# Quantised FFN: hand-off of the transposed quantised hidden tiles through PSUM, with its semaphore counts

A Trainium2 kernel in raw Bass, reviewed for correctness before it was run.

## The reference

~~~python
import numpy as np
import jax
import jax.numpy as jnp
def _softmax(x, axis=-1):
    return jax.nn.softmax(x, axis=axis)
def _gelu(x):
    return jax.nn.gelu(x, approximate=True)
def _silu(x):
    return jax.nn.silu(x)
def _sigmoid(x):
    return jax.nn.sigmoid(x)
def _layernorm(x, axis=-1, eps=1e-05):
    m = jnp.mean(x, axis=axis, keepdims=True)
    v = jnp.var(x, axis=axis, keepdims=True)
    return (x - m) / jnp.sqrt(v + eps)
def _scatter_add(tgt, idx, src, axis=0):
    return tgt.at[idx].add(src)
def _segment_sum(src, seg, n):
    return jax.ops.segment_sum(src, seg, n)
kernel_name = 'mk_decoder_preln_d1_seqx_r2_029c3d'
def setup_inputs(seed: int=0):
    np.random.seed(seed)
    _w = jnp.asarray
    def _rec_inputs():
        import jax
        import jax.numpy as jnp
        _rk = jax.random.key(seed)
        x = 7.22e-05 + 1 * jax.random.normal(jax.random.fold_in(_rk, 1), (4, 1024, 512), jnp.float32)
        _lenS = 1024 - jax.random.randint(jax.random.fold_in(_rk, 7), (4,), 0, max(1, 1024 // 4) + 1, jnp.int32)
        _lenS2 = 1024 - jax.random.randint(jax.random.fold_in(_rk, 8), (4,), 0, max(1, 1024 // 4) + 1, jnp.int32)
        _ctx_1024P = jax.random.normal(jax.random.fold_in(_rk, 11), (4, 16, 512), jnp.float32)
        _ctx_1024c = jax.random.dirichlet(jax.random.fold_in(_rk, 511), 0.3 * jnp.ones((16,), jnp.float32), (4, 1024))
        _ctx_1024t = jnp.einsum('bsk,bkd->bsd', _ctx_1024c, _ctx_1024P)
        _ctx_1024t = _ctx_1024t * jax.lax.rsqrt(jnp.mean(jnp.square(_ctx_1024t)) + 1e-12) * 0.953939
        ctx_1024 = 4.13588e-05 + 0.999923 * (_ctx_1024t + 0.3 * jax.random.normal(jax.random.fold_in(_rk, 611), (4, 1024, 512), jnp.float32))
        return (x, ctx_1024)
    x, ctx_1024 = _rec_inputs()
    def _L0_attn_setup():
        import jax, jax.numpy as jnp
        import numpy as np
        import math
        def _alibi_slopes(n_heads):
            def pow2(n):
                start = 2 ** (-2 ** (-(math.log2(n) - 3)))
                return [start ** i for i in range(n)]
            if math.log2(n_heads).is_integer():
                slopes = pow2(n_heads)
            else:
                closest = 2 ** math.floor(math.log2(n_heads))
                slopes = pow2(closest) + _alibi_slopes(2 * closest).tolist()[0::2][:n_heads - closest]
            return np.asarray(slopes, dtype=np.float32)
        key = jax.random.key(seed)
        ks = jax.random.split(key, 4)
        B, L, D = (2, 1024, 512)
        s = 1.0 / math.sqrt(D)
        return {'x': jax.random.normal(ks[0], (B, L, D), jnp.float32), 'Wqkv': jax.random.normal(ks[1], (D, 3 * D), jnp.float32) * s, 'bqkv': jnp.zeros((3 * D,), jnp.float32), 'Wout': jax.random.normal(ks[2], (D, D), jnp.float32) * s, 'bout': jnp.zeros((D,), jnp.float32)}
    _L0_attn_all = _L0_attn_setup()
    _L0_attn_in = {k: v for k, v in _L0_attn_all.items() if k in ('Wqkv', 'bqkv', 'Wout', 'bout')}
    del _L0_attn_all
    def _L0_xattn_setup():
        import jax, jax.numpy as jnp
        import numpy as np
        B, T, D, H = (4, 1024, 512, 2048)
        S = 128
        EPS = 1e-05
        def _layer_norm(x, gamma, beta):
            mu = jnp.mean(x, axis=-1, keepdims=True)
            var = jnp.mean(jnp.square(x - mu), axis=-1, keepdims=True)
            return (x - mu) * jax.lax.rsqrt(var + EPS) * gamma + beta
        def _aft_local(emb, wq, bq, wk, bk, wv, bv, wo, bo, pos_bias):
            q = emb @ wq + bq
            k = emb @ wk + bk
            v = emb @ wv + bv
            idx = jnp.arange(T)
            mask = (jnp.abs(idx[:, None] - idx[None, :]) < S).astype(pos_bias.dtype)
            w = pos_bias * mask
            max_k = jnp.max(k, axis=1, keepdims=True)
            max_w = jnp.max(w, axis=1, keepdims=True)
            ek = jnp.exp(k - max_k)
            ew = jnp.exp(w - max_w)
            num = jnp.einsum('tj,bjd->btd', ew, ek * v)
            den = jnp.einsum('tj,bjd->btd', ew, ek)
            y = jax.nn.sigmoid(q) * num / den
            return y @ wo + bo
        key = jax.random.key(seed)
        ks = jax.random.split(key, 16)
        sd = 0.02
        return {'x': jax.random.normal(ks[0], (B, T, D), jnp.float32), 'pos_encod': jax.random.normal(ks[1], (B, T, D), jnp.float32), 'wq': jax.random.normal(ks[2], (D, D), jnp.float32) * sd, 'bq': jnp.zeros((D,), jnp.float32), 'wk': jax.random.normal(ks[3], (D, D), jnp.float32) * sd, 'bk': jnp.zeros((D,), jnp.float32), 'wv': jax.random.normal(ks[4], (D, D), jnp.float32) * sd, 'bv': jnp.zeros((D,), jnp.float32), 'wo': jax.random.normal(ks[5], (D, D), jnp.float32) * sd, 'bo': jnp.zeros((D,), jnp.float32), 'pos_bias': jax.random.normal(ks[6], (T, T), jnp.float32) * sd, 'gamma': jnp.ones((D,), jnp.float32), 'beta': jnp.zeros((D,), jnp.float32), 'w1': jax.random.normal(ks[7], (D, H), jnp.float32) * sd, 'b1': jnp.zeros((H,), jnp.float32), 'w2': jax.random.normal(ks[8], (H, D), jnp.float32) * sd, 'b2': jnp.zeros((D,), jnp.float32)}
    _L0_xattn_all = _L0_xattn_setup()
    _L0_xattn_in = {k: v for k, v in _L0_xattn_all.items() if k in ('wq', 'bq', 'wk', 'bk', 'wv', 'bv', 'wo', 'bo', 'pos_bias', 'gamma', 'beta', 'w1', 'b1', 'w2', 'b2')}
    del _L0_xattn_all
    def _L0_ffn_setup():
        import jax, jax.numpy as jnp
        import numpy as np
        B, S, D_MODEL, D_HIDDEN = (4, 1024, 512, 2048)
        def act_quant(x):
            scale = 127.0 / jnp.clip(jnp.max(jnp.abs(x), axis=-1, keepdims=True), 1e-05)
            return jnp.clip(jnp.round(x * scale), -128, 127) / scale
        def weight_quant(w):
            scale = 1.0 / jnp.clip(jnp.mean(jnp.abs(w)), 1e-05)
            return jnp.clip(jnp.round(w * scale), -1, 1) / scale
        def bit_linear(x, w):
            xq = x + jax.lax.stop_gradient(act_quant(x) - x)
            wq = w + jax.lax.stop_gradient(weight_quant(w) - w)
            return jnp.einsum('bsd,hd->bsh', xq, wq)
        def depthwise_conv1d(x_bcl, w, b):
            y = jax.lax.conv_general_dilated(x_bcl, w, window_strides=(1,), padding=[(1, 1)], dimension_numbers=('NCH', 'OIH', 'NCH'), feature_group_count=x_bcl.shape[1])
            return y + b[None, :, None]
        key = jax.random.key(seed)
        ks = jax.random.split(key, 5)
        lim1 = 1.0 / np.sqrt(D_MODEL)
        lim2 = 1.0 / np.sqrt(D_HIDDEN)
        limc = 1.0 / np.sqrt(3.0)
        return {'x': jax.random.normal(ks[0], (B, S, D_MODEL), dtype=jnp.float32), 'w1': jax.random.uniform(ks[1], (D_HIDDEN, D_MODEL), jnp.float32, -lim1, lim1), 'conv_w': jax.random.uniform(ks[2], (D_HIDDEN, 1, 3), jnp.float32, -limc, limc), 'conv_b': jax.random.uniform(ks[3], (D_HIDDEN,), jnp.float32, -limc, limc), 'w2': jax.random.uniform(ks[4], (D_MODEL, D_HIDDEN), jnp.float32, -lim2, lim2)}
    _L0_ffn_all = _L0_ffn_setup()
    _L0_ffn_in = {k: v for k, v in _L0_ffn_all.items() if k in ('w1', 'conv_w', 'conv_b', 'w2')}
    del _L0_ffn_all
    return {'x': x, 'ctx_1024': ctx_1024, 'L0_attn_Wqkv': _L0_attn_in['Wqkv'], 'L0_attn_bqkv': _L0_attn_in['bqkv'], 'L0_attn_Wout': _L0_attn_in['Wout'], 'L0_attn_bout': _L0_attn_in['bout'], 'L0_xattn_wq': _L0_xattn_in['wq'], 'L0_xattn_bq': _L0_xattn_in['bq'], 'L0_xattn_wk': _L0_xattn_in['wk'], 'L0_xattn_bk': _L0_xattn_in['bk'], 'L0_xattn_wv': _L0_xattn_in['wv'], 'L0_xattn_bv': _L0_xattn_in['bv'], 'L0_xattn_wo': _L0_xattn_in['wo'], 'L0_xattn_bo': _L0_xattn_in['bo'], 'L0_xattn_pos_bias': _L0_xattn_in['pos_bias'], 'L0_xattn_gamma': _L0_xattn_in['gamma'], 'L0_xattn_beta': _L0_xattn_in['beta'], 'L0_xattn_w1': _L0_xattn_in['w1'], 'L0_xattn_b1': _L0_xattn_in['b1'], 'L0_xattn_w2': _L0_xattn_in['w2'], 'L0_xattn_b2': _L0_xattn_in['b2'], 'L0_ffn_w1': _L0_ffn_in['w1'], 'L0_ffn_conv_w': _L0_ffn_in['conv_w'], 'L0_ffn_conv_b': _L0_ffn_in['conv_b'], 'L0_ffn_w2': _L0_ffn_in['w2']}
def reference(x, ctx_1024, L0_attn_Wqkv, L0_attn_bqkv, L0_attn_Wout, L0_attn_bout, L0_xattn_wq, L0_xattn_bq, L0_xattn_wk, L0_xattn_bk, L0_xattn_wv, L0_xattn_bv, L0_xattn_wo, L0_xattn_bo, L0_xattn_pos_bias, L0_xattn_gamma, L0_xattn_beta, L0_xattn_w1, L0_xattn_b1, L0_xattn_w2, L0_xattn_b2, L0_ffn_w1, L0_ffn_conv_w, L0_ffn_conv_b, L0_ffn_w2):
    import jax
    import jax.numpy as jnp
    def _L0_attn_ref(x, Wqkv, bqkv, Wout, bout):
        import jax, jax.numpy as jnp
        import numpy as np
        import math
        def _alibi_slopes(n_heads):
            def pow2(n):
                start = 2 ** (-2 ** (-(math.log2(n) - 3)))
                return [start ** i for i in range(n)]
            if math.log2(n_heads).is_integer():
                slopes = pow2(n_heads)
            else:
                closest = 2 ** math.floor(math.log2(n_heads))
                slopes = pow2(closest) + _alibi_slopes(2 * closest).tolist()[0::2][:n_heads - closest]
            return np.asarray(slopes, dtype=np.float32)
        n_heads = 16
        B, L, D = x.shape
        head_dim = D // n_heads
        qkv = (x @ Wqkv + bqkv).reshape(B, L, 3, n_heads, head_dim)
        q, k, v = (qkv[:, :, 0], qkv[:, :, 1], qkv[:, :, 2])
        scores = jnp.einsum('bqhd,bkhd->bhqk', q, k) / math.sqrt(head_dim)
        pos = jnp.arange(L)
        bias = -jnp.abs(pos[None, :] - pos[:, None]).astype(jnp.float32)
        slopes = jnp.asarray(_alibi_slopes(n_heads))
        scores = scores + slopes[None, :, None, None] * bias[None, None]
        probs = jax.nn.softmax(scores, axis=-1)
        out = jnp.einsum('bhqk,bkhd->bqhd', probs, v).reshape(B, L, D)
        return out @ Wout + bout
    def _L0_xattn_ref(x, pos_encod, wq, bq, wk, bk, wv, bv, wo, bo, pos_bias, gamma, beta, w1, b1, w2, b2):
        import jax, jax.numpy as jnp
        import numpy as np
        B, T, D, H = (4, 1024, 512, 2048)
        S = 128
        EPS = 1e-05
        def _layer_norm(x, gamma, beta):
            mu = jnp.mean(x, axis=-1, keepdims=True)
            var = jnp.mean(jnp.square(x - mu), axis=-1, keepdims=True)
            return (x - mu) * jax.lax.rsqrt(var + EPS) * gamma + beta
        def _aft_local(emb, wq, bq, wk, bk, wv, bv, wo, bo, pos_bias):
            q = emb @ wq + bq
            k = emb @ wk + bk
            v = emb @ wv + bv
            idx = jnp.arange(T)
            mask = (jnp.abs(idx[:, None] - idx[None, :]) < S).astype(pos_bias.dtype)
            w = pos_bias * mask
            max_k = jnp.max(k, axis=1, keepdims=True)
            max_w = jnp.max(w, axis=1, keepdims=True)
            ek = jnp.exp(k - max_k)
            ew = jnp.exp(w - max_w)
            num = jnp.einsum('tj,bjd->btd', ew, ek * v)
            den = jnp.einsum('tj,bjd->btd', ew, ek)
            y = jax.nn.sigmoid(q) * num / den
            return y @ wo + bo
        emb = x + pos_encod
        attn = _aft_local(emb, wq, bq, wk, bk, wv, bv, wo, bo, pos_bias)
        a = _layer_norm(attn + emb, gamma, beta)
        ff = jax.nn.relu(a @ w1 + b1) @ w2 + b2
        return _layer_norm(ff + a, gamma, beta)
    def _L0_ffn_ref(x, w1, conv_w, conv_b, w2):
        import jax, jax.numpy as jnp
        import numpy as np
        B, S, D_MODEL, D_HIDDEN = (4, 1024, 512, 2048)
        def act_quant(x):
            scale = 127.0 / jnp.clip(jnp.max(jnp.abs(x), axis=-1, keepdims=True), 1e-05)
            return jnp.clip(jnp.round(x * scale), -128, 127) / scale
        def weight_quant(w):
            scale = 1.0 / jnp.clip(jnp.mean(jnp.abs(w)), 1e-05)
            return jnp.clip(jnp.round(w * scale), -1, 1) / scale
        def bit_linear(x, w):
            xq = x + jax.lax.stop_gradient(act_quant(x) - x)
            wq = w + jax.lax.stop_gradient(weight_quant(w) - w)
            return jnp.einsum('bsd,hd->bsh', xq, wq)
        def depthwise_conv1d(x_bcl, w, b):
            y = jax.lax.conv_general_dilated(x_bcl, w, window_strides=(1,), padding=[(1, 1)], dimension_numbers=('NCH', 'OIH', 'NCH'), feature_group_count=x_bcl.shape[1])
            return y + b[None, :, None]
        h = bit_linear(x, w1)
        h = depthwise_conv1d(h.transpose(0, 2, 1), conv_w, conv_b)
        h = h.transpose(0, 2, 1)
        h = jax.nn.silu(h)
        return bit_linear(h, w2)
    x = x + _L0_attn_ref(_layernorm(x, axis=-1), L0_attn_Wqkv, L0_attn_bqkv, L0_attn_Wout, L0_attn_bout)
    x = x + _L0_xattn_ref(_layernorm(x, axis=-1), ctx_1024, L0_xattn_wq, L0_xattn_bq, L0_xattn_wk, L0_xattn_bk, L0_xattn_wv, L0_xattn_bv, L0_xattn_wo, L0_xattn_bo, L0_xattn_pos_bias, L0_xattn_gamma, L0_xattn_beta, L0_xattn_w1, L0_xattn_b1, L0_xattn_w2, L0_xattn_b2)
    x = x + _L0_ffn_ref(_layernorm(x, axis=-1), L0_ffn_w1, L0_ffn_conv_w, L0_ffn_conv_b, L0_ffn_w2)
    return x
_drawn_inputs = setup_inputs
def setup_inputs(seed=0):
    import zlib
    import numpy as np
    out = dict(_drawn_inputs(seed))
    spreads = {'L0_attn_bqkv': (0.0, 0.1),
     'L0_attn_bout': (0.0, 0.1),
     'L0_xattn_bq': (0.0, 2.0),
     'L0_xattn_bk': (0.0, 2.0),
     'L0_xattn_bv': (0.0, 0.8),
     'L0_xattn_bo': (0.0, 0.1),
     'L0_xattn_gamma': (1.0, 0.2),
     'L0_xattn_beta': (0.0, 0.1),
     'L0_xattn_b1': (0.0, 0.284),
     'L0_xattn_b2': (0.0, 0.1)}
    factors = {'L0_xattn_wq': 8.0, 'L0_xattn_wk': 8.0, 'L0_xattn_pos_bias': 200.0}
    for name, (base, spread) in spreads.items():
        noise = np.random.default_rng([zlib.crc32(name.encode()), seed]).standard_normal(out[name].shape)
        drawn = base * np.exp(spread * noise) if base else spread * noise
        out[name] = jnp.asarray(drawn.astype(out[name].dtype))
    for name, factor in factors.items():
        out[name] = (out[name] * factor).astype(out[name].dtype)
    return out
~~~

## The kernel before

This version failed with a data race:

~~~text
PsumBankConflict: PSUM bank conflict (core 0): PE WRITE(quantised_ffn_turned) and the earlier Activation READ(quantised_ffn_turned) both use PSUM bank 6, partitions 0-31, and nothing orders them: the earlier instruction is Activation instruction #2249 and engine PE is only synchronized with Activation instructions through #2243. Two engines may not access one 2048-byte PSUM bank within the same 32-partition quadrant at the same time, reads included and whether or not their bytes overlap (here partitions 0-127 on Activation and 0-127 on PE): the bank is one single-ported RAM per partition and the hardware does not arbitrate. On trn2 the NEFF runs to completion and NRT reports TRAINIUM_NC_ERROR_TYPE_PSUM_COLLISION (NRT_EXEC_COMPLETED_WITH_ERR, code 1004), a colliding read can return corrupted data and a colliding Activation or DVE write is mostly dropped; measured for every pairing of a PE write, an Activation read or write and a DVE read or write in one block, clean across quadrants and across banks. Order the two with a semaphore wait, or put them on different banks. (neuron-cc's scheduler fences such pairs, in a pass concourse does not run; Tile serializes the accesses to each PSUM bank.)
Prior Instruction I-24421 : ACT TensorCopy wait:S[quantised_ffn_hq_turned]>=1 out=[dt.bfloat16@quantised_ffn_hqT_set:[[4096, 128], [1, 512]]] in=[dt.bfloat16@quantised_ffn_turned_set:[[1024, 128], [1, 512]]]  update:S[quantised_ffn_hqT_ready]++1
[cut]
~~~

Parts that the change does not touch are left out, as marked.

~~~python
import math
from contextlib import ExitStack
import concourse.bass as bass
from concourse import mybir
F32 = mybir.dt.float32
F32R = mybir.dt.float32r
BF16 = mybir.dt.bfloat16
I32 = mybir.dt.int32
ALU = mybir.AluOpType
ACT = mybir.ActivationFunctionType
AX = mybir.AxisListType
P = 128
B, T, D = 4, 1024, 512
HEADS, DH = 16, 32
HID = 2048
N = B * T
KB = D // P
TB = T // P
HALF = 512
HT = HALF // P
EPS = 1e-5
RSQRT_SEED = float(0x5F3759DF)
def memory(nc, ctx, stage):
    def sb(name, shape, dt=F32):
        return ctx.enter_context(nc.sbuf_tensor(f"{stage}_{name}", shape, dt))
    def ps(name, shape, dt=F32):
        return ctx.enter_context(nc.psum_tensor(f"{stage}_{name}", shape, dt))
# ... lines 28 to 32 left out
    def sem(name):
        semaphores.append(nc.alloc_semaphore(f"{stage}_{name}"))
# ... lines 35 to 66 left out
RSQRT_STEPS = 14
def project_qkv(nc, x, Wqkv, bqkv, ffn_w1, ffn_w2, qk_parts, v_rows, w1T_parts, w2T_parts, w_mean):
    SCALE = DH ** -0.5
    W3 = 3 * D
    QF = 2 * KB
    PER_HALF = QF + HT
    ACC, RING = 4, 4
    LATE = QF - 2
    STEPS = 2 * HT + RSQRT_STEPS
    ROUND = 1.5 * 2.0 ** 23
    FLOOR = 1e-5
    WC = HID
    FIRST_GROUP = 2
    with ExitStack() as ctx:
# ... lines 81 to 150 left out
        with nc.Block() as block:
# ... lines 152 to 183 left out
            def _(pool):
# ... lines 185 to 194 left out
                pool.wait_ge(ident_step, 2)
                pool.tensor_copy(ident16[:, :], ident[:, :]).then_inc(wq_const, 1)
                def load_for_sum(k):
                    m, q = k % 2, k // 2
# ... lines 199 to 295 left out
            def _(act):
                def round_x(n, h):
                    for c in range(KB):
                        act.wait_ge(turned_ready, n * KB + c + 1)
                        act.copy(xT_hi[:, h, c], turned[:, c % 2]).then_inc(xhi_ready, 1)
                def sum_group(k):
                    m, q = k % 2, k // 2
# ... lines 303 to 308 left out
                def copy_group(n, m):
                    g = group_of(n)
                    past(act, wq_stored[m], g * 16)
                    for j in range(2):
                        act.wait_ge(wq_turned_ready, 4 * g + 2 * m + j + 1)
                        act.copy(wq_T[:, m, j * 2 * D:(j + 1) * 2 * D], wq_turned[:, j].bitcast(BF16)).then_inc(wq_copied, 1)
                def pair(b, last, weights):
                    for h in range(2):
# ... lines 317 to 320 left out
                        for f in range(QF):
# ... lines 322 to 324 left out
                            past(act, qk_stored[f % RING], (n * (QF // RING) + f // RING) * 16)
                            act.copy(qk_out[:, f % RING, 0], qk_full[:, f % RING]).then_inc(qk_hi_ready, 1)
                            if weights == "sum" and f % 2 == 1 and not (h == 0 and f == 1):
                                sum_group(4 * h + f // 2 - 1)
# ... lines 329 to 335 left out
                def round_w(c):
                    act.wait_ge(w_loaded[c], 16)
                    act.copy(w_hi[:, c], w_raw[:, c]).then_inc(w_hi_ready, 1)
                for c in range(KB - 1):
                    round_w(c)
# ... lines 341 to 431 left out
def attend(nc, qk_parts, v_rows, o_parts):
    GH = P // DH
    QG = 2 * P
    JT = QG // P
    G = T // QG
    NG = HEADS // GH
    SLOPE = 2.0 ** -(2.0 ** -(math.log2(HEADS) - 3))
    PER_GROUP = GH * JT
    UNITS = G * PER_GROUP
    TURNS = B * HEADS // GH
    STACK = 3 * DH
    SPAN = 2 * T - P
    HB = TB // 2
    BIG = 3.0e38
    with ExitStack() as ctx:
# ... lines 447 to 509 left out
        with nc.Block() as block:
# ... lines 511 to 568 left out
            def _(pe):
# ... lines 570 to 592 left out
                def times_v(turn, qg, c):
                    group = turn * G + qg - 1
                    if c == 0:
                        for x in range(2):
                            pe.wait_ge(copied[x], (group + 1) * PER_GROUP)
                        if not (isinstance(group, int) and group == 0):
                            pe.wait_ge(out_ready, group)
                    if qg == 1:
                        pe.wait_ge(v_loaded[c], (turn + 1) * 16)
# ... lines 602 to 634 left out
            def _(act):
                def exp(turn, i):
# ... lines 637 to 643 left out
                    act.activation(probs[:, i % 2], scores[:, i % 2], ACT.Exp, bias=neg_max[:, i % 4:i % 4 + 1],
                                   scale=-1.0, accum_out=den[:, qg % 2, j, h:h + 1]).then_inc(probs_ready, 1)
                def copy(turn, i, x):
                    qg, h, j = split(i)
                    act.wait_ge(turned_ready[x], turn * UNITS + i + 1)
                    if i % PER_GROUP == 0 and exists(turn, qg, 2):
                        act.wait_ge(pv_step, (turn * G + qg - 1) * TB)
                    act.copy(probsT[:, qg % 2, x * HB:(x + 1) * HB, h, j * P:(j + 1) * P], turned[:, x]).then_inc(copied[x], 1)
                def round_out(turn, qg):
                    group = turn * G + qg - 2
                    act.wait_ge(out_ready, group + 1)
                    if not (isinstance(group, int) and group == 0):
                        act.wait_ge(out_stored, group * 16)
                    act.copy(out_parts[:, 0], out_full[:, :]).then_inc(out_hi_ready, 1)
                def store_out(turn, qg):
                    group = turn * G + qg - 2
# ... lines 660 to 663 left out
                def copy_den(turn, qg):
                    act.wait_ge(den_turned_ready, turn * G + qg)
                    act.copy(rdenT[:, :], den_turned[:, 0:QG]).then_inc(rdenT_ready, 1)
                def before(turn, i):
                    qg, k = i // PER_GROUP, i % PER_GROUP
# ... lines 669 to 693 left out
            def _(dve):
# ... lines 695 to 697 left out
                def maximum(turn, i):
# ... lines 699 to 705 left out
                    dve.tensor_tensor_reduce(scores[:, i % 2], scores[:, i % 2], bias_table[:, h, at:at + T], -1.0, BIG,
                                             ALU.add, ALU.min, neg_max[:, i % 4:i % 4 + 1]).then_inc(max_ready, 1)
                def copy(turn, i):
                    qg, h, j = split(i)
                    dve.wait_ge(turned_ready[1], turn * UNITS + i + 1)
                    if i % PER_GROUP == 0 and exists(turn, qg, 2):
                        dve.wait_ge(pv_step, (turn * G + qg - 1) * TB)
                    dve.tensor_copy(probsT[:, qg % 2, HB:TB, h, j * P:(j + 1) * P], turned[:, 1]).then_inc(copied[1], 1)
                def before(turn, i):
                    qg, k = i // PER_GROUP, i % PER_GROUP
                    if k == 0 and exists(turn, qg, 2):
# ... lines 717 to 720 left out
                        dve.wait_ge(pv_step, (group + 1) * TB)
                        dve.tensor_tensor(out_full[:, :], out_acc[:, 0:QG], rdenT[:, :], ALU.mult).then_inc(out_ready, 1)
                    if k == 1 and exists(turn, qg, 1):
                        group = turn * G + qg - 1
# ... lines 725 to 745 left out
def mix_in(nc, x, ctx_rows, o_parts, Wout, bout, wq, bq, wk, bk, wv, bv, bo, x1_rows, emb_rows, expq_rows, ek_cols, ekv_cols, sum_cols, pos_bias, ewT_parts, e0_rows):
    STEPS = 2 * HT + RSQRT_STEPS
    NH = 2 * B
    ADJ = 3
    GROUP = 32
    STACK = 3 * GROUP
    assert NH == TB
    with ExitStack() as ctx:
        sb, ps, sem = memory(nc, ctx, "mix_in")
        NAMES = ("out", "k", "v", "q")
        SOURCES = dict(out=Wout, k=wk, v=wv, q=wq)
# ... lines 757 to 840 left out
        with nc.Block() as block:
# ... lines 842 to 1027 left out
            def _(act):
                def round_w(i, m):
                    act.wait_ge(w_loaded[i % 2], (i // 2 + 1) * 16)
                    act.copy(w_hi[m][:, :, :], w_raw[:, i % 2]).then_inc(w_hi_ready, 1)
                for i in range(3):
                    round_w(i, NAMES[i])
                act.wait_ge(biases_loaded, 5 * 16)
                def round_emb(n, h):
                    for c in range(KB):
                        act.wait_ge(turned_ready, n * KB + c + 1)
                        act.copy(eT_hi[:, c], turned[:, c % 2]).then_inc(ehi_ready, 1)
                def step(n, h, more, b):
                    for tile, bias, ready, read, stored in ((kT, bias_k, k_ready, k_read, ek_stored),
# ... lines 1041 to 1067 left out
                    past(act, ew_stored[n % 2], n // 2 * 32)
                    act.copy(ewT_hi[:, n % 2], band_turned[:, 0:ADJ * P]).then_inc(ew_hi_ready, 1)
                    act.copy(e0_stack[:, n * P:(n + 1) * P], band_turned[0:STACK, ADJ * P:]).then_inc(ew_hi_ready, 1)
                round_emb(0, 0)
                round_w(3, NAMES[3])
                steps(act, step)
            @block.vector
            def _(dve):
# ... lines 1076 to 1080 left out
                def residual_norm(n):
                    s0 = n * STEPS
                    past(dve, x1_stored, n * 16)
                    for t in range(HT):
                        i = n * HT + t
                        dve.wait_ge(x_biased, i + 1)
                        dve.wait_ge(out_ready, i + 1)
                        dve.tensor_tensor(x1[:, t], acc[:, t], x_in[:, t], ALU.add).then_inc(out_read, 1)
                        dve.wait_ge(out_read, i + 1)
# ... lines 1090 to 1156 left out
def mix_out(nc, ewT_parts, e0_rows, wo, gamma, beta, emb_rows, expq_rows, ek_cols, ekv_cols, sum_cols, a_rows):
    ADJ = 3
    GROUP = 32
    STACK = 3 * GROUP
    CR = 4
    KINDS = ("den", "num", "out")
    ACC, LAG = 4, 2
    AHEAD = 2
    STEPS = 2 * HT + RSQRT_STEPS
    with ExitStack() as ctx:
# ... lines 1167 to 1239 left out
        with nc.Block() as block:
# ... lines 1241 to 1340 left out
            def _(pe):
# ... lines 1342 to 1382 left out
                def free_bank(b, s, kind):
# ... lines 1384 to 1388 left out
                    past(pe, read[before], b * TB + step - (LAG if before == "out" else 0) + 1)
                    return acc[:, at % ACC]
                def out_product(b, s):
                    t = s - LAG
# ... lines 1393 to 1425 left out
            def _(act):
                def round_e(b, t, i):
                    act.wait_ge(e_turned, (b * TB + t) * 2 + i + 1)
                    past(act, ready["num"], (b - 1) * TB + min(t + 2, TB))
                    past(act, e_lo_ready, (b * TB + t) * 2 + i - 1)
                    act.copy(e_full[:, i], turned[:, 1]).then_inc(e_full_ready, 1)
                    act.copy(e_hi[:, t, i], turned[:, 1]).then_inc(e_hi_ready, 1)
                def round_sums(b):
                    for i in range(2):
                        act.wait_ge(sums_turned, b * 2 + i + 1)
                        past(act, ready["num"], b * TB)
                        act.copy(sums[:, i], sum_acc[0:STACK, i]).then_inc(sums_hi, 1)
                def round_y(b, t):
                    i = b * TB + t
                    act.wait_ge(y_turned, i + 1)
                    past(act, ready["out"], i - 1)
                    act.copy(yT_hi[:, t % 2], turned[:, 0]).then_inc(y_hi_ready, 1)
                def body(b, first, more):
                    for s in range(TB):
# ... lines 1445 to 1450 left out
                        if first and s == 0:
                            act.wait_ge(loaded, 16)
                            act.copy(w_hi[:, :, :], w_raw).then_inc(w_hi_ready, 1)
                        if more and s == TB - 1:
                            round_sums(b + 1)
# ... lines 1456 to 1463 left out
            def _(dve):
# ... lines 1465 to 1469 left out
                def split_y(b, t):
                    dve.wait_ge(y_hi_ready, b * TB + t + 1)
                    dve.tensor_tensor(yT_lo[:, t % 2], turned[:, 0], yT_hi[:, t % 2].bitcast(F32), ALU.subtract).then_inc(y_lo_ready, 1)
                def divide(b, t):
                    i = b * TB + t
# ... lines 1475 to 1536 left out
def cross_ffn(nc, w1, b1, w2, b2, gamma, beta, a_rows, x1_rows, w_mean, x2_rows, xq_parts, x_units):
    STEPS = 2 * HT + RSQRT_STEPS
    NH = 2 * B
    HB = HID // P
    LAG = 2
    RING = 2
    CHUNKS = HB // 4
    W = HID // CHUNKS
    ROUND = 1.5 * 2.0 ** 23
    LIMIT, FLOOR = 127.0, 1e-5
    XSTEPS = 2 * HT + RSQRT_STEPS
    X_STEPS = 6
    FACTORS_AT, FIRST_X = 4, 6
    with ExitStack() as ctx:
        sb, ps, sem = memory(nc, ctx, "cross_ffn")
        w1_hi = sb("w1_hi", [P, KB, HID], F32R)
        w1_lo = sb("w1_lo", [P, KB, HID], F32R)
# ... lines 1554 to 1573 left out
        nt_square = sb("nt_square", [P, HT])
        ident16 = sb("ident16", [P, P], BF16)
        x_stats = sb("x_stats", [P, HT, 6])
        x_moments = sb("x_moments", [P, HT, 2])
# ... lines 1578 to 1584 left out
        xqT = sb("xqT", [P, 2, D], BF16)
        turned = ps("turned", [P, 2, HALF])
        h_acc = ps("h_acc", [P, 2, HALF])
        out_acc = ps("out_acc", [P, HT, D])
        w_loaded = [sem(f"w_loaded{i}") for i in range(2)]
        rows_loaded = sem("rows_loaded")
# ... lines 1591 to 1600 left out
        h_used = sem("h_used")
        out_ready, out_read = sem("out_ready"), sem("out_read")
        stat_step = sem("stat_step")
        wait_taken = sem("wait_taken")
# ... lines 1605 to 1626 left out
        with nc.Block() as block:
# ... lines 1628 to 1670 left out
            def _(pool):
# ... lines 1672 to 1676 left out
                pool.wait_ge(ident_step, 2)
                pool.tensor_copy(ident16[:, :], ident[:, :]).then_inc(ident16_ready, 1)
                pool.wait_ge(rows_loaded, 4 * 16)
                def step(n, h, more, b):
# ... lines 1681 to 1688 left out
            def _(pe):
                pe.wait_ge(ident_step, 2)
                def turn(n, h, b, blocks):
                    pe.wait_ge(a_loaded[h], (b + 1) * 16)
                    past(pe, xqT_ready, (n - 1) * HT)
                    for c in blocks:
                        pe.wait_ge(alo_ready, n * KB + c + 1)
                        for t in range(HT):
                            last = pe.transpose(turned[:, c % 2, t * P:(t + 1) * P], a_in[:, h, t, c * P:(c + 1) * P], ident[:, :])
                        last.then_inc(turned_ready, 1)
                def w1_product(n, j):
# ... lines 1700 to 1710 left out
                def w2_product(n, j):
# ... lines 1712 to 1714 left out
                    for t in range(HT):
# ... lines 1716 to 1721 left out
                        if j == HB - 1:
                            last.then_inc(out_ready, 1)
                    if j < HB - 1:
                        last.then_inc(h_used, 1)
                def turn_x(n, t):
                    i = n * HT + t
                    pe.wait_ge(xq_ready, i + 1)
                    past(pe, xqT_ready, i - 1)
                    bank = turned[:, t % 2].bitcast(BF16)
                    for c in range(KB):
                        last = pe.transpose(bank[:, c * P:(c + 1) * P], xq[:, t % 2, c * P:(c + 1) * P], ident16[:, :])
                    last.then_inc(xq_turned, 1)
                def step(n, h, more, b):
# ... lines 1735 to 1749 left out
            def _(act):
                def round_w(k):
                    for i, (hi, _, raw) in enumerate(chunk(k)):
                        act.wait_ge(w_loaded[i], (k + 1) * 16)
                        act.copy(hi, raw).then_inc(w_hi_ready, 1)
                def round_a(n):
                    for c in range(KB):
                        act.wait_ge(turned_ready, n * KB + c + 1)
                        if c == 0:
                            past(act, h_ready, n * HB)
                        act.copy(aT_hi[:, c], turned[:, c % 2]).then_inc(ahi_ready, 1)
                def ring_free(n, j):
                    if j == RING - 1:
                        past(act, out_ready, n * HT)
                    elif j >= RING:
                        act.wait_ge(h_used, n * (HB - 1) + j - RING + 1)
                    else:
                        past(act, h_used, (n - 1) * (HB - 1) + HB + j - RING + 1)
                def copy_x(n, t):
                    i = n * HT + t
                    act.wait_ge(xq_turned, i + 1)
                    past(act, xqT_stored[t % 2], (n * (HT // 2) + t // 2) * 16)
                    act.copy(xqT[:, t % 2], turned[:, t % 2].bitcast(BF16)[:, 0:D]).then_inc(xqT_ready, 1)
                def step(n, h, more, b):
                    for j in range(HB):
# ... lines 1775 to 1781 left out
                        ring_free(n, j)
                        act.copy(h_hi[:, j % RING], hidden[:, j % 2]).then_inc(hhi_ready, 1)
                        if isinstance(n, int) and n == 0 and j % (HB // CHUNKS) == 0 and j // (HB // CHUNKS) + 1 < CHUNKS:
                            round_w(j // (HB // CHUNKS) + 1)
# ... lines 1786 to 1794 left out
            def _(dve):
# ... lines 1796 to 1801 left out
                def split_a(n):
                    for c in range(KB):
                        dve.wait_ge(ahi_ready, n * KB + c + 1)
                        dve.tensor_tensor(aT_lo[:, c], turned[:, c % 2], aT_hi[:, c].bitcast(F32), ALU.subtract).then_inc(alo_ready, 1)
                def residual(n, h):
                    past(dve, stored, n * 16)
                    for t in range(HT):
                        i = n * HT + t
                        dve.wait_ge(a_biased, i + 1)
                        dve.wait_ge(out_ready, i + 1)
                        dve.tensor_tensor(z[:, t], out_acc[:, t], a_in[:, h, t], ALU.add).then_inc(out_read, 1)
                def norm(n):
# ... lines 1814 to 1888 left out
def quantised_ffn(nc, w1T_parts, conv_w, conv_b, w2T_parts, w_mean, x2_rows, xq_parts, x_units, out_rows):
    HB = HID // P
    ROUND = 1.5 * 2.0 ** 23
    LIMIT, FLOOR = 127.0, 1e-5
    CR = 3
    SHARE = 4
    UNITS = 2 * B
    TILES = N // P
    H_STEPS = 5
    with ExitStack() as ctx:
        sb, ps, sem = memory(nc, ctx, "quantised_ffn")
        w1T = sb("w1T", [P, KB, HID], BF16)
        w2T = sb("w2T", [P, HB, D], BF16)
        h = sb("h", [P, 2, HB, HALF])
        ident = sb("ident", [P, P])
        ident16 = sb("ident16", [P, P], BF16)
        round_up = sb("round_up", [P, 1])
        round_down = sb("round_down", [P, 1])
        taps = sb("taps", [P, HB, 3])
        conv_bias = sb("conv_bias", [P, HB])
        xqT = sb("xqT", [P, 2, TB, D], BF16)
        unit_row = sb("unit_row", [P, 2, T])
        edges = sb("edges", [P, HB, 2])
        y = sb("y", [P, 2, 2, HALF + 2])
        conv = sb("conv", [P, CR, HALF])
        right_tap = sb("right_tap", [P, 2, HALF])
        bank_max = sb("bank_max", [P, 2, 4])
        h_max = sb("h_max", [P, 2])
        h_inverse = sb("h_inverse", [P, 2])
        h_scale = sb("h_scale", [P, 2])
        h_unit = sb("h_unit", [P, 4])
        h_rounded = sb("h_rounded", [P, 4, D])
        hq = sb("hq", [P, 2, HID], BF16)
        hqT = sb("hqT", [P, 2, HID], BF16)
        x2_in = sb("x2_in", [P, 4, D])
        out = sb("out", [P, 2, D])
        acc = ps("acc", [P, 2, HALF])
        big = ps("big", [P, 4, D])
        turned = ps("turned", [P, 2, D], BF16)
        out_acc = ps("out_acc", [P, D])
        w_loaded = [sem(f"w_loaded{i}") for i in range(2)]
        small_loaded = sem("small_loaded")
        const_step = sem("const_step")
        ident_step = sem("ident_step")
        xq_loaded = [sem(f"xq_loaded{i}") for i in range(2)]
        unit_loaded = [sem(f"unit_loaded{i}") for i in range(2)]
        edges_ready, edges_done = sem("edges_ready"), sem("edges_done")
        h_ready, y_edged, y_ready = sem("h_ready"), sem("y_edged"), sem("y_ready")
        centre_ready = {"act": sem("centre_by_act"), "dve": sem("centre_by_dve")}
        right_ready = sem("right_ready")
        left_added, right_added = sem("left_added"), sem("right_added")
        silu_done = sem("silu_done")
        h_turned, h_maxed, h_step = sem("h_turned"), sem("h_maxed"), sem("h_step")
        h_rounded_up, hq_ready = sem("h_rounded_up"), sem("hq_ready")
        hq_turned, hqT_ready = sem("hq_turned"), sem("hqT_ready")
        out_ready, out_done = sem("out_ready"), sem("out_done")
        x2_loaded = [sem(f"x2_loaded{i}") for i in range(4)]
        stored = [sem(f"stored{i}") for i in range(2)]
        def by_dve(f):
            return f % SHARE == SHARE - 1
        def wait_centre(engine, i):
            past(engine, centre_ready["dve"], (i + 1) // SHARE)
            past(engine, centre_ready["act"], i + 1 - (i + 1) // SHARE)
        def slots(work, turn):
            for u in range(UNITS + 1):
                for f in range(HB):
                    if u < UNITS:
                        work(u, f)
                    turn(u, f)
            for f in range(4):
                turn(UNITS + 1, f)
        def tile_at(u, f, back):
            j = (u - 1) * HT + f // 4 - back
            return j if 0 <= j < TILES else None
        with nc.Block() as block:
# ... lines 1964 to 1987 left out
                    sp.dma_start(tile_of(out_rows, j), out[:, j % 2]).then_inc(stored[j % 2], 16)
                load_x(0)
                sp.dma_start(w1T[:, :, :], w1T_parts.rearrange("k p n -> p k n")).then_inc(w_loaded[0], 16)
                load_x(1)
                sp.dma_start(w2T[:, :, :], w2T_parts.rearrange("f p n -> p f n")).then_inc(w_loaded[1], 16)
                slots(work, turn)
                for i in range(2):
                    sp.wait_ge(stored[i], TILES // 2 * 16)
            @block.gpsimd
            def _(pool):
                with nc.allow_non_contiguous_dma(reason="small convolution weights"):
                    pool.dma_start(taps[:, :, :], conv_w.rearrange("(c p) a k -> p c (a k)", p=P)).then_inc(small_loaded, 16)
                    pool.dma_start(conv_bias[:, :], columns(conv_b, 0, HID)).then_inc(small_loaded, 16)
                pool.memset(round_up[:, :], ROUND).then_inc(const_step, 1)
                pool.memset(round_down[:, :], -ROUND).then_inc(const_step, 1)
                for s in range(2):
                    pool.memset(y[:, 0, s, 0:1], 0.0).then_inc(const_step, 1)
                    pool.memset(y[:, 1, s, HALF + 1:], 0.0).then_inc(const_step, 1)
                identity(pool, ident[:, :], ident_step)
                pool.wait_ge(ident_step, 2)
                pool.tensor_copy(ident16[:, :], ident[:, :]).then_inc(ident_step, 1)
                pool.wait_ge(small_loaded, 32)
                pool.wait_ge(const_step, 6)
                pool.sem_inc(const_step, 1)
                def work(u, f):
                    i = u * HB + f
                    pool.wait_ge(right_ready, i + 1)
                    pool.wait_ge(left_added, i + 1)
                    pool.tensor_tensor(conv[:, i % CR], conv[:, i % CR], right_tap[:, i % 2], ALU.add).then_inc(right_added, 1)
                def round_h(j, groups):
                    for g in groups:
                        pool.wait_ge(h_rounded_up, j * 4 + g + 1)
                        if g == 0:
                            past(pool, hq_turned, 4 * (j - 1))
                        pool.tensor_tensor(hq[:, j % 2, g * D:(g + 1) * D], h_rounded[:, g], round_down[:, :].to_broadcast([P, D]),
                                           ALU.add).then_inc(hq_ready, 1)
                def turn(u, f):
                    j = tile_at(u, f, 1)
                    if j is not None and f % 4 in (0, 1):
                        round_h(j, range(2 * (f % 4), 2 * (f % 4) + 2))
                slots(work, turn)
            @block.tensor
            def _(pe):
                pe.wait_ge(const_step, 7)
                pe.wait_ge(ident_step, 3)
                def edge_products(b):
                    pe.wait_ge(xq_loaded[b % 2], (b // 2 + 1) * 16)
                    past(pe, y_ready, 2 * b * HB - 1)
                    rows = xqT[:, b % 2, HT - 1:HT + 1, :]
                    for f in range(HB):
                        for k, col in ((0, P - 1), (1, 0)):
                            for c in range(KB):
                                last = pe.matmul(acc[:, 0, 2 * f + k:2 * f + k + 1], w1T[:, c, f * P:(f + 1) * P],
                                                 xqT[:, b % 2, HT - 1 + k, c * P + col:c * P + col + 1], start=c == 0, stop=c == KB - 1)
                    last.then_inc(edges_ready, 1)
                def work(u, f):
                    i, b, s = u * HB + f, u // 2, u % 2
                    if f == 0 and s == 0:
                        pe.wait_ge(edges_done, b + 1)
                    past(pe, y_ready, i - 1)
                    for c in range(KB):
                        last = pe.matmul(acc[:, i % 2], w1T[:, c, f * P:(f + 1) * P], xqT[:, b % 2, s * HT:(s + 1) * HT, c * P:(c + 1) * P],
                                         start=c == 0, stop=c == KB - 1)
                    last.then_inc(h_ready, 1)
                def turn_h(j, groups):
                    u, t = j // HT, j % HT
                    for g in groups:
                        if t == 0:
                            pe.wait_ge(silu_done, u * HB + 4 * (g + 1))
                        past(pe, h_rounded_up, (j - 1) * 4 + g + 1)
                        for k in range(4):
                            last = pe.transpose(big[:, g, k * P:(k + 1) * P], h[:, u % 2, g * 4 + k, t * P:(t + 1) * P], ident[:, :])
                        last.then_inc(h_turned, 1)
                def turn_hq(j, groups):
                    for g in groups:
                        pe.wait_ge(hq_ready, j * 4 + g + 1)
                        past(pe, hqT_ready, j * 4 + g - 1)
                        for k in range(4):
                            at = (g * 4 + k) * P
                            last = pe.transpose(turned[:, g % 2, k * P:(k + 1) * P], hq[:, j % 2, at:at + P], ident16[:, :])
                        last.then_inc(hq_turned, 1)
                def w2_product(j, blocks):
                    if blocks[0] == 0:
                        past(pe, out_done, j)
                    for f in blocks:
                        if f % 4 == 0:
                            pe.wait_ge(hqT_ready, j * 4 + f // 4 + 1)
                        last = pe.matmul(out_acc[:, :], hqT[:, j % 2, f * P:(f + 1) * P], w2T[:, f], start=f == 0, stop=f == HB - 1)
                    if blocks[-1] == HB - 1:
                        last.then_inc(out_ready, 1)
                def turn(u, f):
                    r = f % 4
                    here, last, before = (tile_at(u, f, back) for back in range(3))
                    if r == 0 and before is not None:
                        w2_product(before, range(HB // 2, HB))
                    if r in (1, 2):
                        groups = range(2 * (r - 1), 2 * r)
                        if here is not None:
                            turn_h(here, groups)
                        if last is not None:
                            turn_hq(last, groups)
                    if r == 3 and last is not None:
                        w2_product(last, range(HB // 2))
                    if f == HB - 1 and u % 2 == 1 and u < UNITS - 1:
                        edge_products(u // 2 + 1)
                pe.wait_ge(w_loaded[0], 16)
                edge_products(0)
                pe.wait_ge(w_loaded[1], 16)
                slots(work, turn)
            @block.scalar
            def _(act):
                act.wait_ge(const_step, 7)
                def silu(i):
                    act.wait_ge(right_added, i + 1)
                    u, f = i // HB, i % HB
                    if f == 0:
                        past(act, h_turned, (u - 1) * HT * 4)
                    act.activation(h[:, u % 2, f], conv[:, i % CR], ACT.Silu).then_inc(silu_done, 1)
                def work(u, f):
                    i, s = u * HB + f, u % 2
                    act.wait_ge(y_ready, i + 1)
                    if not by_dve(i):
                        past(act, silu_done, i - CR + 1)
                        act.activation(conv[:, i % CR], y[:, s, i % 2, 1:HALF + 1], ACT.Identity, bias=conv_bias[:, f:f + 1],
                                       scale=taps[:, f, 1:2]).then_inc(centre_ready["act"], 1)
                    past(act, right_added, i - 1)
                    act.wait_ge(y_edged, i + 1)
                    act.activation(right_tap[:, i % 2], y[:, s, i % 2, 2:HALF + 2], ACT.Identity, scale=taps[:, f, 2:3])\
                        .then_inc(right_ready, 1)
                    if i >= 2:
                        silu(i - 2)
                def round_h_up(j):
                    act.wait_ge(h_step, (j + 1) * H_STEPS)
                    for g in range(4):
                        past(act, hq_ready, (j - 1) * 4 + g + 1)
                        act.activation(h_rounded[:, g], big[:, g], ACT.Identity, bias=round_up[:, :], scale=h_scale[:, j % 2:j % 2 + 1])\
                            .then_inc(h_rounded_up, 1)
                def copy_hq(j, groups):
                    for g in groups:
                        act.wait_ge(hq_turned, j * 4 + g + 1)
                        if g == 0:
                            past(act, out_ready, j - 1)
                        act.copy(hqT[:, j % 2, g * D:(g + 1) * D], turned[:, g % 2]).then_inc(hqT_ready, 1)
                def turn(u, f):
                    r = f % 4
                    if u == UNITS and f == 0:
                        silu(UNITS * HB - 2)
                        silu(UNITS * HB - 1)
                    last = tile_at(u, f, 1)
                    if r == 0 and last is not None:
                        round_h_up(last)
                    if r in (1, 2) and last is not None:
                        copy_hq(last, range(2 * (r - 1), 2 * r))
                slots(work, turn)
            @block.vector
            def _(dve):
                def find_edges(b):
                    dve.wait_ge(edges_ready, b + 1)
                    dve.wait_ge(unit_loaded[b % 2], (b // 2 + 1) * 16)
                    past(dve, y_edged, 2 * b * HB)
                    dve.tensor_tensor(edges[:, :, :], acc[:, 0, 0:2 * HB].rearrange("p (f k) -> p f k", k=2),
                                      unit_row[:, b % 2, HALF - 1:HALF + 1].unsqueeze(1).to_broadcast([P, HB, 2]), ALU.mult)\
                        .then_inc(edges_done, 1)
                def dequantise(i):
                    u, f = i // HB, i % HB
                    b, s = u // 2, u % 2
                    wait_centre(dve, i - 2)
                    past(dve, right_ready, i - 1)
                    past(dve, left_added, i - 1)
                    dve.wait_ge(edges_done, b + 1)
                    edge = slice(HALF + 1, HALF + 2) if s == 0 else slice(0, 1)
                    dve.tensor_copy(y[:, s, i % 2, edge], edges[:, f, 1 - s:2 - s]).then_inc(y_edged, 1)
                    dve.wait_ge(h_ready, i + 1)
                    dve.tensor_tensor(y[:, s, i % 2, 1:HALF + 1], acc[:, i % 2], unit_row[:, b % 2, s * HALF:(s + 1) * HALF], ALU.mult)\
                        .then_inc(y_ready, 1)
                def centre(i):
# ... lines 2164 to 2168 left out
                def add_left(i):
# ... lines 2170 to 2173 left out
                    dve.scalar_tensor_tensor(out=conv[:, i % CR], in0=y[:, u % 2, i % 2, 0:HALF], scalar=taps[:, f, 0:1], in1=conv[:, i % CR],
                                             op0=ALU.mult, op1=ALU.add).then_inc(left_added, 1)
                def find_max(j, groups):
                    for g in groups:
                        dve.wait_ge(h_turned, j * 4 + g + 1)
                        if g == 0:
# ... lines 2180 to 2196 left out
                def finish(j):
                    dve.wait_ge(x2_loaded[j % 4], (j // 4 + 1) * 16)
                    past(dve, stored[j % 2], j // 2 * 16)
                    dve.wait_ge(out_ready, j + 1)
                    dve.scalar_tensor_tensor(out=out[:, j % 2], in0=out_acc[:, :], scalar=h_unit[:, j % 4:j % 4 + 1], in1=x2_in[:, j % 4],
                                             op0=ALU.mult, op1=ALU.add).then_inc(out_done, 1)
# ... lines 2203 to 2226 left out
def decoder_layer(nc, x, ctx_1024, attn_Wqkv, attn_bqkv, attn_Wout, attn_bout, wq, bq, wk, bk, wv, bv, wo, bo, pos_bias,
                  gamma, beta, xw1, xb1, xw2, xb2, w1, conv_w, conv_b, w2, out):
    def dram(name, shape, dt=F32):
        return nc.dram_tensor(name, shape, dt, kind="Internal").ap()
# ... lines 2231 to 2242 left out
    with ExitStack() as ctx:
        w_mean = ctx.enter_context(nc.sbuf_tensor("w_mean", [P, 2], F32))[:, :]
# ... lines 2245 to 2251 left out
INPUTS = ["x", "ctx_1024", "L0_attn_Wqkv", "L0_attn_bqkv", "L0_attn_Wout", "L0_attn_bout",
# ... lines 2253 to 2256 left out
def kernel(**inputs):
# ... lines 2258 to 2262 left out
    for name in INPUTS:
        arrays[name] = np.ascontiguousarray(inputs[name])
        tensors.append(nc.dram_tensor(name, list(arrays[name].shape), mybir.dt.from_np(arrays[name].dtype), kind="ExternalInput").ap())
    out = nc.dram_tensor("out", [B, T, D], F32, kind="ExternalOutput").ap()
# ... lines 2267 to 2270 left out
~~~

## The change

The stage transposes each quantised hidden tile on the tensor engine into a bf16 PSUM tile, which the scalar engine copies to `hqT` for the second matmul. Both halves of that PSUM tile share one 2 KiB bank, so the change treats the whole bank as one buffer. The tensor engine fills it with two groups (eight 128-column transposes), signals once, and waits for one 1024-column copy before refilling it. The counts on `hq_turned` and `hqT_ready` drop from four to two per tile, and every wait on them is rescaled.

~~~diff
--- before.py
+++ after.py
@@ -1923,9 +1923,9 @@
         x2_in = sb("x2_in", [P, 4, D])
         out = sb("out", [P, 2, D])
         acc = ps("acc", [P, 2, HALF])
         big = ps("big", [P, 4, D])
-        turned = ps("turned", [P, 2, D], BF16)
+        turned = ps("turned", [P, 2 * D], BF16)
         out_acc = ps("out_acc", [P, D])
         w_loaded = [sem(f"w_loaded{i}") for i in range(2)]
         small_loaded = sem("small_loaded")
         const_step = sem("const_step")
@@ -2017,9 +2017,9 @@
                 def round_h(j, groups):
                     for g in groups:
                         pool.wait_ge(h_rounded_up, j * 4 + g + 1)
                         if g == 0:
-                            past(pool, hq_turned, 4 * (j - 1))
+                            past(pool, hq_turned, 2 * (j - 1))
                         pool.tensor_tensor(hq[:, j % 2, g * D:(g + 1) * D], h_rounded[:, g], round_down[:, :].to_broadcast([P, D]),
                                            ALU.add).then_inc(hq_ready, 1)
                 def turn(u, f):
                     j = tile_at(u, f, 1)
@@ -2058,21 +2058,21 @@
                         for k in range(4):
                             last = pe.transpose(big[:, g, k * P:(k + 1) * P], h[:, u % 2, g * 4 + k, t * P:(t + 1) * P], ident[:, :])
                         last.then_inc(h_turned, 1)
                 def turn_hq(j, groups):
+                    past(pe, hqT_ready, j * 2 + groups[0] // 2)
                     for g in groups:
                         pe.wait_ge(hq_ready, j * 4 + g + 1)
-                        past(pe, hqT_ready, j * 4 + g - 1)
                         for k in range(4):
                             at = (g * 4 + k) * P
-                            last = pe.transpose(turned[:, g % 2, k * P:(k + 1) * P], hq[:, j % 2, at:at + P], ident16[:, :])
-                        last.then_inc(hq_turned, 1)
+                            last = pe.transpose(turned[:, (g % 2 * 4 + k) * P:(g % 2 * 4 + k + 1) * P], hq[:, j % 2, at:at + P], ident16[:, :])
+                    last.then_inc(hq_turned, 1)
                 def w2_product(j, blocks):
                     if blocks[0] == 0:
                         past(pe, out_done, j)
                     for f in blocks:
-                        if f % 4 == 0:
-                            pe.wait_ge(hqT_ready, j * 4 + f // 4 + 1)
+                        if f % 8 == 0:
+                            pe.wait_ge(hqT_ready, j * 2 + f // 8 + 1)
                         last = pe.matmul(out_acc[:, :], hqT[:, j % 2, f * P:(f + 1) * P], w2T[:, f], start=f == 0, stop=f == HB - 1)
                     if blocks[-1] == HB - 1:
                         last.then_inc(out_ready, 1)
                 def turn(u, f):
@@ -2122,13 +2122,13 @@
                         past(act, hq_ready, (j - 1) * 4 + g + 1)
                         act.activation(h_rounded[:, g], big[:, g], ACT.Identity, bias=round_up[:, :], scale=h_scale[:, j % 2:j % 2 + 1])\
                             .then_inc(h_rounded_up, 1)
                 def copy_hq(j, groups):
-                    for g in groups:
-                        act.wait_ge(hq_turned, j * 4 + g + 1)
-                        if g == 0:
-                            past(act, out_ready, j - 1)
-                        act.copy(hqT[:, j % 2, g * D:(g + 1) * D], turned[:, g % 2]).then_inc(hqT_ready, 1)
+                    s = groups[0] // 2
+                    act.wait_ge(hq_turned, j * 2 + s + 1)
+                    if s == 0:
+                        past(act, out_ready, j - 1)
+                    act.copy(hqT[:, j % 2, s * 2 * D:(s + 1) * 2 * D], turned[:, :]).then_inc(hqT_ready, 1)
                 def turn(u, f):
                     r = f % 4
                     if u == UNITS and f == 0:
                         silu(UNITS * HB - 2)
~~~

## The check

The check is the build for the chip, then a run in the instruction-level simulator with its race detector on. The run must end, and the outputs must be finite and agree with the reference within bounds. The ways it can end:

A. it passes
B. a data race: two accesses to the same memory (SBUF, PSUM or DRAM) that nothing orders, a PSUM bank conflict among them
C. a semaphore race: a wait that different increments can meet, or an increment or clear that is not ordered with a wait and can change what the wait sees
D. deadlock or hang: instructions wait on each other for ever, whether the build finds the cycle, the simulator stops, or the run times out
E. NaN or inf turns up in an output or on the way
F. wrong values: finite, but they differ from the reference by more than the check allows
G. a read of memory that was never written or still holds another tile's data, or an access out of bounds
H. the build refuses the kernel: no space, an operand or instruction that the hardware rules do not allow, or a check of the builder such as low-precision accumulation
I. the chip stops the program with an error

## The review, before the run

**Bank 6, `turned`.** It is 1024 bf16 = 2048 bytes, one bank. With `acc` (2), `big` (4) and `out_acc` (1), all eight banks are used. Let m = 2j+s number the fills.
- PE waits `past(pe, hqT_ready, j * 2 + groups[0] // 2)`, which is m copies, before fill m.
- ACT waits `hq_turned >= j * 2 + s + 1`, which is m+1 fills.

PE writes and ACT reads now alternate strictly, so the reported conflict is closed. Columns `(g % 2 * 4 + k) * P` cover 0..1023 once each. The copy's destination `s * 2 * D:(s + 1) * 2 * D` matches.

**Rescaled waits.**
- Pool refills `hq[j % 2]` after `hq_turned >= 2*(j-1)`, so tiles 0..j-2 are turned. Correct.
- `w2_product` waits at f=0 for 2j+1 and at f=8 for 2j+2. Correct.
- `hqT[j % 2]` is rewritten after `out_ready >= j-1`, when tile j-2 has been consumed. Correct.

Each of the two semaphores has one incrementing engine, so no ambiguous wait is visible.

**Other banks.**
- `big[g]`: PE waits for `h_rounded_up` of the previous tile. ACT waited for all of that tile's `h_step`, which follows the DVE maximum.
- `acc`: guarded by `y_ready` at i-1 and by `edges_done`.
- `out_acc`: guarded by `out_done` and `out_ready`.

**Order within a tile slot.** Let q = (u-1)*4 + f//4. In slot q:
- r=0: ACT rounds tile q-1.
- r=0,1: Pool finishes rounding tile q-1.
- r=1,2: PE turns tile q-1 and ACT copies it.
- r=3: PE issues the first half of `w2_product(q-1)`.
- r=0 of slot q+1: PE issues the second half of that product.

The r=2 fill waits for the r=1 copy, which needs only PE work already issued. The pairing makes no cycle in steady state.

**Numerics and dtypes.** Quantised integers up to 127 are exact in bf16. The bf16 transposes keep their dtype and write even, aligned runs. No new unwritten read is visible.

**The drain, which deserves the least trust.** `TILES` = 4096/128 = 32, `UNITS` = 8 and `HT` = 4. Tile j is `here` at q=j, `last` at q=j+1 and `before` at q=j+2, so tile 31 must reach q=33.

The main loop ends at u=8, f=15, which is q=31. The tail is `for f in range(4): turn(UNITS + 1, f)`. There `tile_at(9, f, back)` is 32 - back for all four values of f, so only q=32 is visited.

In that tail PE does the following:
- f=0: `before` = 30, so the second half of tile 30.
- f=1,2: `turn_hq(31, ...)`.
- f=3: `w2_product(31, range(HB // 2))`, blocks 0..7 only.

Blocks 8..15 of tile 31 require r=0 with `before` = 31, which is u=9, f=4. That trip does not exist, and the PE body ends at `slots(work, turn)` with nothing after it. Only the second half executes `last.then_inc(out_ready, 1)`, so `out_ready` stops at 31.

`finish(31)` would wait in `dve.wait_ge(out_ready, j + 1)` for 32. If the omitted DVE code never calls `finish(31)`, tile 31 is not stored. SP's closing `sp.wait_ge(stored[i], TILES // 2 * 16)` then needs 256 on `stored[1]`, while odd tiles 1..29 give 15 × 16 = 240. Both branches wait for ever.

The earlier run stopped at the first tile's PSUM conflict, so the tail was never exercised. The change does not touch it.

**Remaining doubt.** The SP and DVE bodies are partly omitted. A race there could be reported before the end of the stage, but the visible guards give no sign of one.

A 3%, B 5%, C 1%, D 86%, E 1%, F 2%, G 1%, H 1%, I 0%.

Forecast: D.

## The result

The version deadlocked.

~~~text
DeadlockException: Deadlock detected!
simulate(): machine quiescent with 5 timeline(s) still parked — deadlock:
  core 0 I-28053: parked on SemWait { wait: SyncWait { sync_type: semaphore, id: 134, ant_name: Some("quantised_ffn_stored1"), wait_mode: sem_ge_imm, wait_value: Some(256), wait_reg: None }, receive_overhead_ns: 0 }
  core 0 I-28059: parked on SemWait { wait: SyncWait { sync_type: semaphore, id: 97, ant_name: Some("barrier_Pool_Activation_PE_DVE_SP_release"), wait_mode: sem_ge_imm, wait_value: Some(1), wait_reg: None }, receive_overhead_ns: 4 }
  core 0 I-28061: parked on SemWait { wait: SyncWait { sync_type: semaphore, id: 97, ant_name: Some("barrier_Pool_Activation_PE_DVE_SP_release"), wait_mode: sem_ge_imm, wait_value: Some(1), wait_reg: None }, receive_overhead_ns: 12 }
  core 0 I-28063: parked on SemWait { wait: SyncWait { sync_type: semaphore, id: 97, ant_name: Some("barrier_Pool_Activation_PE_DVE_SP_release"), wait_mode: sem_ge_imm, wait_value: Some(1), wait_reg: None }, receive_overhead_ns: 11 }
  core 0 I-28067: parked on SemWait { wait: SyncWait { sync_type: semaphore, id: 96, ant_name: Some("barrier_Pool_Activation_PE_DVE_SP_gather"), wait_mode: sem_ge_imm, wait_value: Some(4), wait_reg: None }, receive_overhead_ns: 8 }
  The program has branches, so an instruction said to be still to come may never run.
  Core 0: SP is stuck at I-28053 (UnconditionalBranch, just after kernel.py:1988): quantised_ffn_stored1 (Sem134) is 240 and must be >= 256. Everything found on this core that adds to it has run; SP I-20298 (DMACopy, kernel.py:1988) is the last in program order.
  Core 0: PL is stuck at I-28067 (EventSemaphore, just before kernel.py:30): barrier_Pool_Activation_PE_DVE_SP_gather (Sem96) is 3 and must be >= 4. SP I-28064 (Drain, just after kernel.py:1988) would add 1, but comes 1 instruction after I-28053, where SP is stuck; 4 more instructions would add to it.
  Core 0: DVE is stuck at I-28063 (EventSemaphore, just after kernel.py:2201): barrier_Pool_Activation_PE_DVE_SP_release (Sem97) is 0 and must be >= 1. PL I-28068 (EventSemaphore, just before kernel.py:30) would add 4, but comes 1 instruction after I-28067, where PL is stuck; 1 more instruction would add to it.
  Core 0: ACT is stuck at I-28059 (EventSemaphore, just after kernel.py:2130): barrier_Pool_Activation_PE_DVE_SP_release (Sem97) is 0 and must be >= 1. PL I-28068 (EventSemaphore, just before kernel.py:30) would add 4, but comes 1 instruction after I-28067, where PL is stuck; 1 more instruction would add to it.
  ... the rest is left out
~~~

## The repair

A later version passed the same check. Against the failing version:

~~~diff
--- before.py
+++ after.py
@@ -1949,19 +1949,19 @@
         def wait_centre(engine, i):
             past(engine, centre_ready["dve"], (i + 1) // SHARE)
             past(engine, centre_ready["act"], i + 1 - (i + 1) // SHARE)
         def slots(work, turn):
             for u in range(UNITS + 1):
                 for f in range(HB):
                     if u < UNITS:
                         work(u, f)
                     turn(u, f)
-            for f in range(4):
+            for f in range(8):
                 turn(UNITS + 1, f)
         def tile_at(u, f, back):
             j = (u - 1) * HT + f // 4 - back
             return j if 0 <= j < TILES else None
         with nc.Block() as block:
             @block.sync
             def _(sp):
                 def load_x(b):
                     past(sp, h_ready, 2 * (b - 1) * HB)
~~~

## Why

**The fault.** The tail of `slots` in the failing version runs four trips, and the last tile needs at least five:

`for f in range(4):`
`    turn(UNITS + 1, f)`

`tile_at` gives `(u - 1) * HT + f // 4 - back`. With `UNITS` = 8, `HT` = 4 and `TILES` = 32, let q = (u-1)*4 + f//4. Tile j is `here` at q = j, `last` at j+1 and `before` at j+2, so tile 31 needs q = 33. The main loop ends at u = 8, f = 15, which is q = 31. The tail has u = 9 and f = 0..3, which is q = 32 only.

**What each engine does in that tail.**
- PE at f=0 finishes tile 30 with `w2_product(before, range(HB // 2, HB))`.
- PE at f=1 and f=2 turns tile 31, and ACT copies it.
- PE at f=3 issues `w2_product(last, range(HB // 2))`, blocks 0 to 7 of tile 31.
- Blocks 8 to 15 belong to u=9, f=4. That trip does not exist, so the `last.then_inc(out_ready, 1)` of tile 31 is never issued.

**How the message comes about.** SP runs its slots and then waits in `sp.wait_ge(stored[i], TILES // 2 * 16)`, that is, for 16 × 16 = 256. Odd tiles 1 to 29 are 15 stores, which give 15 × 16 = 240. This is the tool's "quantised_ffn_stored1 (Sem134) is 240 and must be >= 256". The tool adds "Everything found on this core that adds to it has run". The wait on `stored[0]` stands earlier in SP's code and was passed, which fits 16 even tiles.

In code order, SP's wait comes after every store that was emitted, and nothing after it adds to `stored1`. So the holder is an instruction that was never emitted, and no cycle of instructions is involved. The barrier follows from this. Pool waits at the gather semaphore, which is 3 of 4. The missing addition is SP's Drain, "1 instruction after I-28053, where SP is stuck". ACT and DVE wait for the release, which Pool would issue one instruction after its own wait.

DVE is at the barrier and not at `dve.wait_ge(out_ready, j + 1)`. Its body had therefore ended without `finish(31)`, which would have needed `out_ready` at 32.

**The repair.** `for f in range(8):` adds u=9, f=4..7, which is q = 33. There `before` is 31, while `here` and `last` give 33 and 32, and `tile_at` returns `None` for both. At f=4 PE issues blocks 8 to 15. Their wait `pe.wait_ge(hqT_ready, j * 2 + f // 8 + 1)` asks for 64, and 32 tiles of two copies reach exactly 64. `out_ready` then reaches 32. SP, Pool, PE and ACT are seen to walk `slots`, so one line extends them together; DVE's walk is left out above. This is a cure: the work of the last tile is now emitted, and the later version passed, with its outputs compared to the reference. Lowering the final wait to 240 would only hide the hang and leave the last tile unstored (not run).

**What has nothing to do with it.** The tile shape of `turned`, the rescaled `hq_turned` and `hqT_ready` waits, `turn_hq` and `copy_hq` all stay in the version that passed. The range of four was already in the earlier version. That run ended at a PSUM conflict whose prior instruction waited on `hq_turned` >= 1, the first group of tile 0, so it never came near the tail. The change removed that stop and let the run reach the older fault.

**Not settled.** SP's and DVE's calls by trip are left out above. That they store and finish tile 31 in the added trips is inferred from the passing run.

## On a chip

Yes: the chip would hang as well, because no issued instruction can raise `stored1` from 240 to 256, and the last 128-row tile of the output would stay unwritten. This rests on the code; the Trainium skill's "Debugging Trainium Hangs" lists an unsatisfiable semaphore wait as a cause of kernel hangs.

## The review in hindsight

The review named the fault and the letter. The deciding step was to leave the changed lines once their counts closed and walk the last tile through the drain: "There `tile_at(9, f, back)` is 32 - back for all four values of f, so only q=32 is visited." It then found the PE work that was lost, blocks 8 to 15 of tile 31.

It could not see DVE's call of `finish`, so it worked out both outcomes: DVE waiting for `out_ready` 32, or DVE done and SP short of stores. The second is what ran, and its figure, "15 × 16 = 240" against 256, is the tool's figure. Giving both branches was sound, since each ends in a hang.

Its reading of the changed hand-off also held: those lines are unchanged in the version that passed. It also explained why the earlier run was no evidence about the tail, which had stopped at the first tile.

## What to carry to other kernels

In a software pipeline unrolled by a shared driver, compute the trip at which the last tile meets its deepest stage, and check that the drain loop reaches it on every engine. Here a stage two slots behind, split across a slot boundary, needed a second tail slot. When a change removes an error that stopped the run early, count the final waits against the increments actually emitted to the end of the program, because the code after the old stop has not been exercised.
